# A change to a kernel

A Trainium2 kernel in raw Bass. Each change is traced through the code before it is run; then its result is given, and at the end why.

## The inputs

From the reference program:

~~~python
kernel_name = 'mk_early_fusion_d2_tok_img512_r4_6f2d3e'
~~~

The reference program's inputs, by name, type and shape:

~~~text
x: float32 [32, 1, 128, 128]
txt: float32 [32, 77, 128]
L0_tok_W1_w: float32 [128, 256]
L0_tok_W1_b: float32 [128]
L0_tok_W1_sw: float32 [128, 256]
L0_tok_W1_sb: float32 [128]
L0_tok_W2_w: float32 [128, 256]
L0_tok_W2_b: float32 [128]
L0_tok_W2_sw: float32 [128, 256]
L0_tok_W2_sb: float32 [128]
L0_tok_W3_w: float32 [128, 128]
L0_tok_W3_b: float32 [128]
L0_tok_eps_in1: float32 [256]
L0_tok_eps_out1: float32 [128]
L0_tok_eps_in2: float32 [256]
L0_tok_eps_out2: float32 [128]
L0_attn_w_qkv: float32 [384, 128]
L0_attn_w_proj: float32 [128, 128]
L0_attn_b_proj: float32 [128]
L0_ffn_gfc1_w: float32 [128, 128]
L0_ffn_gfc1_b: float32 [128]
L0_ffn_gfc2_w: float32 [8, 128]
L0_ffn_gfc2_b: float32 [8]
L0_ffn_W1: float32 [512, 128]
L0_ffn_b1: float32 [512]
L0_ffn_W2: float32 [128, 512]
L0_ffn_b2: float32 [128]
L0_ffn_ln_g: float32 [128]
L0_ffn_ln_b: float32 [128]
L0_ffn_tv_W1: float32 [8, 512, 128]
L0_ffn_tv_b1: float32 [8, 512]
L0_ffn_tv_W2: float32 [8, 128, 512]
L0_ffn_tv_b2: float32 [8, 128]
L0_ffn_tv_ln_g: float32 [8, 128]
L0_ffn_tv_ln_b: float32 [8, 128]
L1_attn_Wq: float32 [128, 128]
L1_attn_bq: float32 [128]
L1_attn_Wk: float32 [128, 128]
L1_attn_bk: float32 [128]
L1_attn_Wv: float32 [128, 128]
L1_attn_bv: float32 [128]
L1_attn_Wp: float32 [128, 128]
L1_attn_bp: float32 [128]
L1_ffn_gate_w: float32 [8, 128]
L1_ffn_biases: float32 [8]
L1_ffn_w1: float32 [8, 128, 256]
L1_ffn_w3: float32 [8, 128, 256]
L1_ffn_w2: float32 [8, 256, 128]
L1_ffn_sw1: float32 [128, 256]
L1_ffn_sw3: float32 [128, 256]
L1_ffn_sw2: float32 [256, 128]
~~~

## The kernel

This version passes the check below. Parts that the changes do not touch are left out, as marked.

~~~python
from contextlib import ExitStack
import concourse.bass as bass
from concourse import mybir
P = 128
B, NP_, NT, D = 32, 64, 77, 128
N = NP_ + NT
T = B * N
NTAIL = N - P
CH = 376
NCH = T // CH
SUB = 94
NSUB = CH // SUB
# ... lines 13 to 15 left out
E = 8
F = 512
HID = 256
# ... lines 19 to 24 left out
ACT = mybir.ActivationFunctionType
AX = mybir.AxisListType.X
F32 = mybir.dt.float32
F32R = mybir.dt.float32r
CONST = {}
_at = 0
for _name, _n in (("ident", 128), ("centre", 128), ("average", 128), ("pos", NP_), ("jmask", 8),
                  ("hmask", H), ("vmask", 128), ("tmask", HT), ("dsel", NTAIL), ("rep", 72),
                  ("rank", E), ("select", E * 128)):
    CONST[_name] = (_at, _n)
    _at += _n
NCONST = _at
VECS = ["W1_b", "W1_sb", "W2_b", "W2_sb", "eps_out1", "eps_out2", "W3_b", "b_proj", "gfc1_b", "b2",
        "ln_g", "ln_b", "bq", "bk", "bv", "bp", "b1n", "b2n", "eo1", "eo2", "lng", "lnb", "bpn",
        "eps", "tmp0", "tmp1"]
VEC = {n: i for i, n in enumerate(VECS)}
SLOT = {n: i for i, n in enumerate(["W3", "gfc1", "proj", "v0", "Wq", "Wk", "Wv", "Wp",
# ... lines 42 to 48 stand in the diff
def reuse(eng, sem, u, depth):
    if is_known(u):
        if u >= depth:
            eng.wait_ge(sem, u - depth + 1)
    else:
        eng.wait_ge(sem, u - depth + 1)
def reuse3(eng, sem, u):
    if not is_known(u) or u >= 2:
        eng.wait_ge(sem, u * 3 - 3)
def run_steps(eng, units, lag, body, head):
    total = units + lag
    rounds = (units - head) // 2
    for t in range(head):
        body(t, t % 2)
    with eng.Fori(0, rounds) as i:
        for r in range(2):
            body(i * 2 + (head + r), r)
    for t in range(head + 2 * rounds, total):
        body(t, t % 2)
def live(t, k, units):
    return not is_known(t) or 0 <= t - k < units
def early_fusion(nc, x, txt, tok, attn0, ffn, attn1, moe, const, out, stop=99):
    with ExitStack() as ctx:
# ... lines 72 to 74 left out
        def S(name):
            if name not in sems:
                sems[name] = ctx.enter_context(nc.semaphore(name))
            return sems[name]
# ... lines 79 to 81 left out
        bank = [ps[0][:, :], ps[1][:, :]] + [ps3a[:, i, :] for i in range(3)] + [ps3b[:, i, :] for i in range(3)]
# ... lines 83 to 121 left out
        a_v = take(2 * 2 * P).rearrange("p (k m n) -> p k m n", k=2, m=2)
# ... lines 123 to 138 left out
        wparts = sb("wparts", [P, 2, 3 * (E + 1) * HID], F32R)
        ln_late = sb("ln_late", [P, 4, CH])
        middle = ctx.enter_context(ExitStack())
        wraw_e = sb("wraw_e", [P, 3 * (E + 1) * HID], scope=middle)
        m_w1, m_w3, m_w2 = (wraw_e[:, i * (E + 1) * HID:(i + 1) * (E + 1) * HID] for i in range(3))
# ... lines 144 to 178 left out
        m_c40 = sb("m_c40", [P, NCH * NSUB, KC], scope=router)
        router.close()
        m_cb = sb("m_cb", [P, 2, CH])
        m_a = sb("m_a", [P, 3, CH])
        m_g = sb("m_g", [P, 3, CH])
        m_hf = sb("m_hf", [P, 3, CH])
        m_hh = sb("m_hh", [P, 3, CH], F32R)
        m_hl = sb("m_hl", [P, 3, CH], F32R)
        m_f = sb("m_f", [P, CH])
        m_o = sb("m_o", [P, NSUB, D])
        def expert(part, kind, e, k):
            at = (kind * (E + 1) + e) * HID + k * P
            return wparts[:, part, at:at + P]
        def chunk(buf, c, n=CH):
            return buf[:, bass.ds(c * n, n)]
        def sample(buf, b):
            return buf[:, bass.ds(b * N, N)]
# ... lines 196 to 201 stand in the diff
            v = w2m[:, :, :].rearrange("p b (k j g) -> p g k j b", k=4, j=8)
            return v[:, bass.ds(c * 2 + s // 2, 1), 2 * (s % 2):2 * (s % 2) + 2].rearrange("p a k j b -> p (a k) j b")
        def gate_hidden(t):
            return hbuf[:, t % 4 // 2, 2 * (t % 2):2 * (t % 2) + 2, :]
        def merged_bias(b, k):
            return w1m[:, bass.ds(b, 1), F + k]
        turns = []
        for t in range(2):
            for k in range(2):
                for half in range(2):
                    turns.append((f"x{t}", [(xq[:, t, 4 * half + i, k * P:(k + 1) * P], P) for i in range(4)],
                                  xT[:, k, t * 1024:(t + 1) * 1024].rearrange("p (q w) -> p w q", w=8)[:, 4 * half:4 * half + 4, :], P))
            for g in ((2, 0), (1, 3))[t]:
                rows = P if g < 3 else E
                turns.append((("n0", "n1", "noisy", "n1")[g], [(wN[0:rows, 4 * g + i, :], rows) for i in range(4)],
                              wT[:, 4 * g:4 * g + 4, 0:rows], rows))
        for g in range(8):
# ... lines 219 to 223 left out
        def _(sp):
# ... lines 225 to 236 left out
            nat = {"W3": tok["W3_w"], "gfc1": ffn["gfc1_w"], "proj": attn0["w_proj"], "v0": attn0["w_qkv"][256:384]}
            for n, a in nat.items():
                sp.dma_start(wN[:, SLOT[n], :], a).then_inc(S("nat_in"), 16)
            nat = {"Wq": attn1["Wq"], "Wk": attn1["Wk"], "Wv": attn1["Wv"], "Wp": attn1["Wp"]}
            for n, a in nat.items():
                sp.dma_start(wN[:, SLOT[n], :], a).then_inc(S("nat_in"), 16)
            for n, a in {"gfc2": ffn["gfc2_w"], "gate": moe["gate_w"], "tvg": ffn["tv_ln_g"], "tvs": ffn["tv_ln_b"]}.items():
                sp.dma_start(wN[0:E, SLOT[n], :], a).then_inc(S("nat_in"), 16)
            sp.dma_start(V("W3_b"), tok["W3_b"].unsqueeze(1)).then_inc(S("w3b_in"), 16)
            sp.dma_start(txn[0:NT, :, :], txt.rearrange("b n d -> n b d")).then_inc(S("txt_in"), 16)
            for k in range(2):
                sp.dma_start(wqk[:, k, :], attn0["w_qkv"][128 * k:128 * k + 128]).then_inc(S("vec_in"), 16)
            for n, a in {"b_proj": attn0["b_proj"], "gfc1_b": ffn["gfc1_b"], "b2": ffn["b2"], "ln_g": ffn["ln_g"],
                         "ln_b": ffn["ln_b"], "bq": attn1["bq"], "bk": attn1["bk"], "bv": attn1["bv"], "bp": attn1["bp"]}.items():
                sp.dma_start(V(n), a.unsqueeze(1)).then_inc(S("vec_in"), 16)
            sp.dma_start(cst[0:KC, first:], const[0:KC, first:]).then_inc(S("select_in"), 16)
            sp.dma_start(tvb[0:E, 0:F], ffn["tv_b1"]).then_inc(S("tvb_in"), 16)
            sp.dma_start(tvb[0:E, F:F + D], ffn["tv_b2"]).then_inc(S("tvb_in"), 16)
            sp.dma_start(tvb[E:E + 1, 0:F], ffn["b1"].unsqueeze(0)).then_inc(S("tvb_in"), 16)
# ... lines 256 to 263 stand in the diff
                def load(n, r):
                    if not (is_known(n) and n == 0):
                        sp.wait_ge(S("mg_mm"), n * 8 + (4 * r - 4))
                    at = (n * 2 + (r - 8 * w)) * 1024
                    sp.dma_start(tvc[0:64, r, :], tvr[:, bass.ds(at, 1024)]).then_inc(S(f"tv_in{r}"), 16)
                    sp.dma_start(tvc[64:72, r, :], bsr[:, bass.ds(at, 1024)]).then_inc(S(f"tv_in{r}"), 16)
                if w == 0:
                    load(0, 0)
                    load(0, 1)
                with sp.Fori(1 if w == 0 else 4, 4 if w == 0 else 8) as n:
                    for r in range(2):
                        load(n, r)
            meet(sp, "lnf")
            for i, (dst, src) in enumerate(((m_w1, "w1"), (m_w3, "w3"))):
                sp.dma_start(dst[:, 0:E, :], moe[src].rearrange("e d h -> d e h")).then_inc(S(f"moe_in{i}"), 16)
                sp.dma_start(dst[:, E, :], moe["s" + src]).then_inc(S(f"moe_in{i}"), 16)
# ... lines 280 to 287 stand in the diff
            if stop > 8:
                sp.sem_inc(S("stored"), 16)
                with sp.Fori(0, NCH) as c:
                    sp.wait_ge(S("out_copied"), c + 1)
                    sp.dma_start(o[bass.ds(c, 1)].rearrange("a p s d -> (a p) s d"), m_o[0:SUB]).then_inc(S("stored"), 16)
                sp.wait_ge(S("stored"), 16 * (NCH + 1))
            else:
                for n, v in (("tvb_in", 64), ("g9_in", 16), ("moe_in0", 32), ("moe_in1", 32), ("moe_in2", 64), ("bias_in", 16), ("select_in", 16)):
                    sp.wait_ge(S(n), v)
                sp.dma_start(out.rearrange("b n d -> (b n d)").rearrange("(p t) -> p t", p=P), hT[:, :]).then_inc(S("stored"), 16)
                sp.wait_ge(S("stored"), 16)
        def route_pe(pe, t, done):
            if 0 <= t - 1 < NCH:
                pe.wait_ge(S("r_sc"), t)
                if t >= 2:
                    pe.wait_ge(S("r_s"), t - 1)
                for s in range(NSUB):
                    mm = pe.transpose(bank[7][0:SUB, s * E:(s + 1) * E], m_sc[0:E, (t - 1) % 2, s * SUB:(s + 1) * SUB], ident[0:E, 0:E])
                mm.then_inc(S("r_tr"), 1)
            if 0 <= t < NCH:
                pe.wait_ge(S("ln_out"), done + t + 1)
                pe.matmul(bank[6][0:E, 0:CH], W("gate")[:, 0:E], chunk(xn, t), start=True, stop=True).then_inc(S("r_mm"), 1)
        def route_act(act, t):
            if 0 <= t < NCH:
# ... lines 312 to 314 left out
                act.copy(m_sc[0:E, t % 2, :], bank[6][0:E, 0:CH]).then_inc(S("r_sc"), 1)
# ... lines 316 to 319 left out
        def ln_pe(pe, name):
            done = NCH * NORMS.index(name)
            ln_a = ln_early if name in ("ln1", "ln2") else ln_late
            src = xn if name == "lnf" else hT
            follows = name == "lna"
            def body(t, r):
                if live(t, 0, NCH):
                    if t >= 4 or follows:
                        pe.wait_ge(S("ln_out"), t + (done - 3))
# ... lines 329 to 337 left out
            for t in range(NCH + 2):
                body(t, t % 4)
                if name == "lnm":
                    route_pe(pe, t - 4, done)
            if name == "lnm":
                for t in range(NCH - 2, NCH + 1):
                    route_pe(pe, t, done)
        def ln_act(act, name):
            done = NCH * NORMS.index(name)
            ln_a = ln_early if name in ("ln1", "ln2") else ln_late
            follows = name == "lna"
            def body(t, r):
                if live(t, 0, NCH):
                    act.wait_ge(S("ln_cen"), t + (done + 1))
                    if t >= 4 or follows:
                        act.wait_ge(S("ln_out"), t + (done - 3))
# ... lines 354 to 360 left out
            for t in range(NCH + 2):
                body(t, t % 4)
                if name == "lnm":
                    route_act(act, t - 4)
            if name == "lnm":
                for t in range(NCH - 2, NCH):
                    route_act(act, t)
        def ln_dve(dve, name):
            done = NCH * NORMS.index(name)
            ln_a = ln_early if name in ("ln1", "ln2") else ln_late
            def high_part(k):
                kind = slice(k * (E + 1) * HID, (k + 1) * (E + 1) * HID)
                dve.wait_ge(S(f"moe_in{k}"), 16 * (2 if k < 2 else 4))
                dve.tensor_copy(wparts[:, 0, kind], wraw_e[:, kind]).then_inc(S("w_high"), 1)
            def body(t, r):
                if name == "lnf" and t in (5, 8):
                    high_part(t // 8)
                if name == "lna" and t == 0:
                    high_part(2)
                dve.wait_ge(S("ln_rs"), t + (done + 1))
                if name != "lnf":
                    dve.tensor_tensor(chunk(xn, t), bank[r][:, 0:CH], ln_a[:, r, :], ALU.mult).then_inc(S("ln_out"), 1)
                else:
                    dve.scalar_tensor_tensor(chunk(xn, t), bank[r][:, 0:CH], V("lng"), ln_a[:, r, :], ALU.mult, ALU.mult).then_inc(S("ln_out"), 1)
                    dve.wait_ge(S("ln_out"), t + (done + 1))
                    dve.scalar_tensor_tensor(chunk(hT, t), chunk(xn, t), V("lnb"), chunk(hT, t), ALU.add, ALU.add).then_inc(S("lnf_added"), 1)
                if name == "lnm":
                    dve.wait_ge(S("ln_out"), t + (done + 1))
                    dve.tensor_copy(chunk(xh, t), chunk(xn, t)).then_inc(S("xh_ready"), 1)
            for t in range(NCH):
                body(t, t % 4)
                if name == "lnm":
                    route_dve(dve, t - 3)
            if name == "lnm":
                for t in range(NCH - 3, NCH):
                    route_dve(dve, t)
        @block.gpsimd
        def _(pool):
            pool.memset(V("eps"), LN_EPS).then_inc(S("eps_set"), 1)
            pool.memset(g9[:, B:B + 1], 1.0).then_inc(S("g9_ones"), 1)
            for c in range(4):
                pool.wait_ge(S("tok_n"), c + 1)
                pool.tensor_tensor(mish[:, c % 2, 4, :], mish[:, c % 2, 0, :], mish[:, c % 2, 2, :], ALU.mult).then_inc(S("tok_p"), 1)
# ... lines 404 to 417 stand in the diff
                def stage_w(t, r):
                    reuse(pool, S("f_y"), t, 2)
                    pool.tensor_copy(wst[:, r, F:2 * F], w2m[:, bass.ds(t, 1), :].rearrange("p a f -> p (a f)")).then_inc(S("f_w2"), 1)
                run_steps(pool, B, 0, stage_w, 2)
            meet(pool, "lnf")
            if stop > 6:
                pool.memset(b_v[:, :, :, :], 0.0).then_inc(S("b_v_zero"), 1)
            step = (E + 1) * HID
# ... lines 426 to 433 stand in the diff
                    reuse3(pool, S("b_s_done"), t)
                    pool.tensor_tensor(b_km[:, r], b_k[:, r, :].unsqueeze(1).to_broadcast([P, H, N]),
                                       C("hmask").unsqueeze(2).to_broadcast([P, H, N]), ALU.mult).then_inc(S("b_km_ready"), 1)
                if live(t, 1, B):
                    q = (r - 1) % 2
                    reuse(pool, S("b_v_done"), t - 1, 2)
                    pool.tensor_copy(b_x[:, q, :], sample(xn, t - 1))
                    pool.tensor_copy(b_xt[:, q, :].rearrange("p (h n) -> p h n", h=H),
                                     xn[:, bass.ds((t - 1) * N + P, NTAIL)].unsqueeze(1).to_broadcast([P, H, NTAIL])).then_inc(S("b_x_ready"), 1)
            if stop > 6:
                run_steps(pool, B, 1, masked_keys, 4)
            meet(pool, "lnm")
            pool.memset(m_c40[:, :, :], 0.0).then_inc(S("c40_zero"), 1)
            for c in range(NCH if stop > 7 else 0):
                pool.wait_ge(S("xh_ready"), c + 1)
                pool.tensor_tensor(chunk(xl, c), chunk(xn, c), chunk(xh, c).bitcast(F32), ALU.subtract)
            meet(pool, "moe")
            if stop > 8:
                pool.sem_inc(S("m_lo"), 3)
                def low_parts(c):
                    for v in range(UN):
                        s = v % 3
                        pool.wait_ge(S("m_hi"), c * UN + (v + 1))
                        pool.tensor_tensor(m_hl[:, s, :], m_hf[:, s, :], m_hh[:, s, :].bitcast(F32), ALU.subtract).then_inc(S("m_lo"), 1)
# ... lines 458 to 461 left out
        def _(pe):
            pe.wait_ge(S("const_in"), 16)
            pe.wait_ge(S("psum_zero"), 8)
            def turn(units):
                sources = {"x0": ("xq_ready", 1), "x1": ("xq_ready", 2), "noisy": ("noisy", 2), "n0": ("nat_in", 16 * 12),
                           "n1": ("nat_in", 16 * 12), "text": ("txt_in", 16)}
                for u in units:
                    kind, srcs, _, rows = turns[u]
                    name, count = sources[kind]
# ... lines 471 to 501 left out
            pe.wait_ge(S("turned_out"), len(X0) + len(X1))
            gate(2)
            project(0)
            value(2)
            gate(3)
            turn(TEXT[0:4])
            project(1)
            value(3)
            turn(TEXT[4:8])
            project(2)
            pe.wait_ge(S("turned_out"), len(turns))
            pe.wait_ge(S("vec_in"), 16 * 11)
            pe.matmul(bank[5][:, 0:P], wqk[:, 0, :], wqk[:, 1, :], start=True, stop=True)
            pe.matmul(bank[5][:, P:2 * P], wN[:, SLOT["v0"], :], W("proj"), start=True, stop=True)
            pe.wait_ge(S("wp_scaled"), 1)
            pe.matmul(bank[5][:, 2 * P:2 * P + 1], W("Wp"), V("bv"), start=True, stop=True).then_inc(S("wprod"), 1)
            project(3)
# ... lines 519 to 525 stand in the diff
                    reuse(pe, S("a_u_ready"), t, 1)
                    pe.matmul(bank[0][:, 0:N], pq[:, 0, :], sample(xn, t), start=True, stop=True).then_inc(S("a_u_done"), 1)
                if live(t, 3, B):
                    pe.wait_ge(S("a_a_ready"), t - 2)
                    reuse(pe, S("a_t_ready"), t - 3, 2)
                    tp = bank[5 + q]
                    pe.transpose(tp[:, 0:P], a_e[:, q, 0, 0:P], ident)
                    pe.transpose(tp[:, P:N], a_e[0:NTAIL, q, 1, 0:P], ident[0:NTAIL, 0:NTAIL])
# ... lines 534 to 539 stand in the diff
                    pe.matmul(sc[:, 0:N], a_u[:, q, 0:P], sample(xn, t - 1), start=True, stop=True)
                    pe.matmul(sc[0:NTAIL, N:2 * N], a_u[:, q, P:N], sample(xn, t - 1), start=True, stop=True, skip_group_check=True).then_inc(S("a_s_done"), 1)
                if live(t, 3, B):
                    pe.wait_ge(S("a_x_ready"), t - 2)
                    reuse(pe, S("a_v_ready"), t - 3, 1)
                    pe.matmul(bank[7][:, 0:P], a_x[:, q, 0:P], pq[:, 1, :], start=True, stop=True)
                    pe.matmul(bank[7][0:NTAIL, P:2 * P], a_x[:, q, P:N], pq[:, 1, :], start=True, stop=True, skip_group_check=True).then_inc(S("a_v_done"), 1)
                if live(t, 4, B):
                    pe.wait_ge(S("a_v_ready"), t - 3)
                    pe.wait_ge(S("a_t_ready"), t - 3)
                    reuse(pe, S("a_h"), t - 4, 2)
                    o = bank[3 + r][:, 0:N]
                    pe.matmul(o, W("v0"), sample(xn, t - 4), start=True, stop=False)
                    pe.matmul(o, a_v[:, r, 0, :], a_t[:, r, 0, :], start=False, stop=False)
                    pe.matmul(o, a_v[0:NTAIL, r, 1, :], a_t[0:NTAIL, r, 1, :], start=False, stop=True).then_inc(S("a_o_done"), 1)
            if stop > 2:
                run_steps(pe, B, 4, attn0_step, 6)
# ... lines 557 to 565 stand in the diff
                pe.matmul(bank[4][0:E, 0:B], W("gfc2")[:, 0:E], ghm[:, :], start=True, stop=True).then_inc(S("g_mm"), 1)
                pe.wait_ge(S("g9_ready"), 2)
                pe.matmul(bank[5][0:72, 0:B], C("rep", E + 1), g9[:, 0:B], start=True, stop=True).then_inc(S("grep_mm"), 1)
                pe.wait_ge(S("tvb_in"), 64)
                for k in range(5):
                    mm = pe.matmul(bank[6][:, k * B:(k + 1) * B], tvb[:, k * P:(k + 1) * P], g9[:, 0:B], start=True, stop=True, skip_group_check=True)
                mm.then_inc(S("bm_mm"), 1)
                pe.wait_ge(S("gblk_ready"), 1)
                def merge(n, r):
                    pe.wait_ge(S(f"tv_in{r}"), n * 32 + 32)
                    for s in range(4):
                        if not (is_known(n) and n == 0):
                            pe.wait_ge(S("mg_act" if s % 2 == 0 else "mg_dve"), n * 4 + (2 * r + s // 2 - 3))
                        for k in range(2):
                            mm = pe.matmul(bank[4 * r + s][:, k * 256:(k + 1) * 256], tvc[:, r, (2 * s + k) * P:(2 * s + k + 1) * P],
                                           gblk[:, :, :].rearrange("p j b -> p (j b)"), start=True, stop=True, skip_group_check=True)
                        mm.then_inc(S("mg_mm"), 1)
# ... lines 583 to 590 left out
                def ffn_step(t, r):
                    if live(t, 0, B):
                        pe.wait_ge(S("f_w1"), t + 1)
                        reuse(pe, S("f_h_act"), t, 2)
                        reuse(pe, S("f_h_dve"), t, 2)
                        for k in range(4):
                            mm = pe.matmul(bank[2 * r + k // 2][:, (k % 2) * N:(k % 2) * N + N], wst[:, r, k * P:(k + 1) * P],
                                           sample(xn, t), start=True, stop=True, skip_group_check=True)
                        mm.then_inc(S("f_mm"), 1)
                    if live(t, 1, B):
                        q = (r - 1) % 2
                        pe.wait_ge(S("f_w2"), t)
                        pe.wait_ge(S("f_h_act"), t)
                        pe.wait_ge(S("f_h_dve"), t)
                        reuse(pe, S("f_res"), t - 1, 2)
                        for k in range(4):
                            mm = pe.matmul(bank[4 + q][:, 0:N], wst[:, q, F + k * P:F + (k + 1) * P], hbuf[:, q, k, :],
                                           start=k == 0, stop=k == 3)
                        mm.then_inc(S("f_y"), 1)
                run_steps(pe, B, 1, ffn_step, 4)
            meet(pe, "lnf")
            if stop > 5:
# ... lines 613 to 619 stand in the diff
                    reuse(pe, S("b_vm_ready"), t - 2, 1)
                    if is_known(t) and 0 < t < 3:
                        pe.wait_ge(S("b_k_ready"), t)
                    xs = sample(xn, t)
                    pe.matmul(bank[0][:, 0:N], W("Wq"), xs, start=True, stop=True)
                    pe.matmul(bank[0][:, N:2 * N], W("Wk"), xs, start=True, stop=True, skip_group_check=True).then_inc(S("b_qk_done"), 1)
                if live(t, 3, B):
                    pe.wait_ge(S("b_en_ready"), t - 2)
                    pe.wait_ge(S("b_tt_ready"), t - 2)
                    reuse(pe, S("b_et_act"), t - 3, 1)
                    reuse(pe, S("b_et_dve"), t - 3, 1)
                    ee = b_e[:, q]
                    for h in range(H):
                        pe.transpose(bank[5 + h // 4][:, (h % 4) * P:(h % 4) * P + P], ee[:, h, 0:P], ident)
                    pe.transpose(bank[7][:, 0:HT], ee[0:HT, 8, 0:P], ident[0:HT, 0:HT])
                    pe.transpose(bank[7][0:HT, HT:HT + P], b_ek[:, q, :], ident)
                    pe.matmul(bank[7][0:HT, HT + P:HT + N], b_tt[0:HT, q, :], C("dsel", HT), start=True, stop=True, skip_group_check=True).then_inc(S("b_t_done"), 1)
                if live(t, 4, B):
# ... lines 638 to 643 stand in the diff
                        if not (is_known(t) and t == 1):
                            pe.wait_ge(S("b_e_ready"), (t - 2) * 3 + (g + 1))
                        n = 3 if g < 2 else 2
                        mm = pe.matmul(ps3a[:, g, 0:n * N], b_q[:, q, 0:P], b_km[:, q, 3 * g:3 * g + n, :].rearrange("p h n -> p (h n)"), start=True, stop=True)
                        if g == 2:
                            mm = pe.matmul(ps3a[0:HT, 2, 2 * N:3 * N], b_qm[:, q].rearrange("p h n -> p (h n)"), b_k[:, q, :], start=True, stop=True, skip_group_check=True)
                        mm.then_inc(S("b_s_done"), 1)
                if live(t, 2, B):
                    pe.wait_ge(S("b_x_ready"), t - 1)
                    pe.wait_ge(S("b_k_ready"), min(t + 1, B) if is_known(t) else t + 1)
                    pe.matmul(bank[0][:, 0:P], b_x[:, r, 0:P], W("Wv"), start=True, stop=True)
                    pe.matmul(bank[0][0:HT, P:2 * P], b_xt[:, r, :], W("Wv"),
                              start=True, stop=True, skip_group_check=True).then_inc(S("b_v_done"), 1)
                if live(t, 3, B):
                    pe.wait_ge(S("b_et_act"), t - 2)
                    pe.wait_ge(S("b_et_dve"), t - 2)
                    pe.wait_ge(S("b_vm_ready"), t - 2)
                    reuse(pe, S("b_h"), t - 3, 1)
# ... lines 662 to 667 left out
            meet(pe, "lnm")
            if stop > 7:
                ln_pe(pe, "lnm")
# ... lines 671 to 678 left out
            meet(pe, "moe")
            if stop > 8:
# ... lines 681 to 687 left out
                def three(dst, e, kind, k, high, low, start, stop_):
                    pe.matmul(dst, expert(0, kind, e, k), high, start=start, stop=False)
                    pe.matmul(dst, expert(0, kind, e, k), low, start=False, stop=False)
                    return pe.matmul(dst, expert(1, kind, e, k), high, start=False, stop=stop_)
# ... lines 692 to 727 left out
        def _(act):
# ... lines 729 to 741 left out
            def turned(units):
                for u in units:
                    kind, srcs, dst, rows = turns[u]
                    act.wait_ge(S("turned"), u + 1)
                    act.copy(dst, bank[5 + u % 3][:, 0:len(srcs) * rows].rearrange("p (a b) -> p a b", a=len(srcs))).then_inc(S("turned_out"), 1)
# ... lines 747 to 753 left out
                act.activation(mish[:, c % 2, 1, :], mish[:, c % 2, 1, :], ACT.Exp).then_inc(S("tok_e"), 1)
            turned(X0)
            act.wait_ge(S("n_b"), 2)
            gate_bias(0)
            gate_exp(0)
            gate_bias(1)
            turned(X1)
            gate_exp(1)
            gate_bias(2)
            gate_exp(2)
            gate_bias(3)
            turned(TEXT[0:4])
            turned(TEXT[4:8])
            gate_exp(3)
            act.wait_ge(S("wprod"), 1)
            act.copy(pq[:, :, :], bank[5][:, 0:2 * P].rearrange("p (a b) -> p a b", a=2))
            act.activation(V("bpn"), bank[5][:, 2 * P:2 * P + 1], ACT.Identity, bias=V("bp"))
# ... lines 771 to 782 stand in the diff
                    reuse(act, S("a_t_done"), t - 1, 2)
# ... lines 784 to 799 stand in the diff
                    reuse(act, S("gh_sum"), t, 4)
                    act.activation(gate_hidden(t).rearrange("p a n -> p (a n)"), bank[t % 4][:, 0:GB], ACT.Relu, bias=V("gfc1_b")).then_inc(S("gh_done"), 1)
                for w in range(2):
                    with act.Fori(4 * w, 4 * w + 4) as n:
                        for r in range(2):
                            for s in (0, 2):
                                act.wait_ge(S("mg_mm"), n * 8 + (4 * r + s + 1))
                                act.copy(merged_dst(w, n * 2 + (r - 8 * w), s),
                                         bank[4 * r + s].rearrange("p (g j b) -> p g j b", g=2, j=8)).then_inc(S("mg_act"), 1)
                act.wait_ge(S("bm_copied"), 1)
                act.wait_ge(S("mg_act"), 32)
                act.wait_ge(S("mg_dve"), 32)
                def ffn_step(t, r):
                    if live(t, 0, B):
                        reuse(act, S("f_mm"), t, 2)
                        act.copy(wst[:, r, 0:F], w1m[:, bass.ds(t, 1), 0:F].rearrange("p a f -> p (a f)")).then_inc(S("f_w1"), 1)
                    if live(t, 1, B):
                        q = (r - 1) % 2
                        act.wait_ge(S("f_mm"), t)
                        reuse(act, S("f_y"), t - 1, 2)
                        act.activation(hbuf[:, q, 0, :], bank[2 * q][:, 0:N], ACT.Relu, bias=merged_bias(t - 1, 0))
                        act.activation(hbuf[:, q, 1, :], bank[2 * q][:, N:2 * N], ACT.Relu, bias=merged_bias(t - 1, 1)).then_inc(S("f_h_act"), 1)
                run_steps(act, B, 1, ffn_step, 4)
            meet(act, "lnf")
            if stop > 5:
# ... lines 825 to 831 stand in the diff
                    reuse3(act, S("b_s_done"), t)
                    act.activation(b_q[:, r, :], bank[0][:, 0:N], ACT.Identity, bias=V("bq")).then_inc(S("b_q_ready"), 1)
                    reuse(act, S("b_km_ready"), t, 2)
                    act.activation(b_k[:, r, :], bank[0][:, N:2 * N], ACT.Identity, bias=V("bk")).then_inc(S("b_k_ready"), 1)
                if live(t, 3, B):
                    act.wait_ge(S("b_t_done"), t - 2)
                    reuse(act, S("b_o_done"), t - 3, 2)
                    act.copy(b_et[:, (r - 3) % 2, 0:4, 0:P], bank[5].rearrange("p (h n) -> p h n", h=4)).then_inc(S("b_et_act"), 1)
                if live(t, 1, B):
                    q = (r - 1) % 2
                    reuse(act, S("b_t_done"), t - 1, 2)
                    for h in range(9):
                        if h % 3 == 0:
                            act.wait_ge(S("b_nm_ready"), (t - 1) * 3 + (h // 3 + 1))
                        rows = P if h < 8 else HT
                        ins = act.activation(b_e[0:rows, q, h, :], ps3a[0:rows, h // 3, (h % 3) * N:(h % 3) * N + N], ACT.Exp,
# ... lines 848 to 852 left out
            meet(act, "lnm")
            if stop > 7:
                ln_act(act, "lnm")
            if stop > 8:
# ... lines 857 to 861 left out
                act.copy(m_c40[0:SUB, :, 0:E], m_chi[0:SUB].bitcast(F32)).then_inc(S("comb"), 1)
                for c in range(0, NCH, 2):
                    act.wait_ge(S("ct_tr"), c + 1)
                    act.copy(m_ct[0:KC, c * CH:(c + 1) * CH], bank[c % 8][0:KC, 0:CH]).then_inc(S("ct0"), 1)
            meet(act, "moe")
            if stop > 8:
                act.sem_inc(S("cb_taken"), 1)
                def out_act(n):
                    act.wait_ge(S("m_tr"), n + 1)
                    act.wait_ge(S("stored"), n * 16)
                    act.copy(m_o[0:SUB], bank[7][0:SUB].rearrange("p (s d) -> p s d", s=NSUB)).then_inc(S("out_copied"), 1)
                def high_part(c, v):
                    act.wait_ge(S("m_prod"), c * UN + (v + 4))
                    act.wait_ge(S("m_y"), c * UN + (v + 1))
                    act.copy(m_hh[:, v % 3, :], m_hf[:, v % 3, :]).then_inc(S("m_hi"), 1)
                def chunk_act(c, first=False):
                    for v in range(UN):
# ... lines 879 to 888 left out
                        if v % 2 == 1 and cb < E:
                            act.wait_ge(S("cb_mm"), c * E + (cb + 1))
                            act.wait_ge(S("cb_used"), c * E + (cb + 1))
                            act.copy(m_cb[:, cb % 2, :], bank[7][:, 0:CH]).then_inc(S("cb_taken"), 1)
# ... lines 893 to 900 left out
        def _(dve):
# ... lines 902 to 945 left out
                dve.wait_ge(S("tok_r"), c + 1)
                dve.tensor_tensor(m[:, 4, :], m[:, 4, :], m[:, 3, :], ALU.mult).then_inc(S("tok_q"), 1)
                dve.wait_ge(S("tok_q"), c + 1)
                dve.wait_ge(S("tok_v"), c + 1)
                dve.scalar_tensor_tensor(tokx[:, c % 2, :], bank[2 * (c % 2) + 1], V("b2n"), m[:, 4, :], ALU.add, ALU.mult).then_inc(S("tok_x"), 1)
                if c == 1:
                    dve.wait_ge(S("turned_out"), len(X0) + len(X1))
                    dve.tensor_scalar(W("Wp"), W("Wp"), D ** -0.5, None, ALU.mult).then_inc(S("wp_scaled"), 1)
            dve.wait_ge(S("vec_in"), 16 * 11)
            for k, (v, n) in enumerate((("ln_g", "lng"), ("ln_b", "lnb"))):
                dve.tensor_scalar(tvln[:, k, :], W("tvg" if k == 0 else "tvs")[:, 0:E], V(v), None, ALU.subtract).then_inc(S("ln_d"), 1)
                dve.wait_ge(S("ln_d"), 3 * k + 1)
                dve.tensor_reduce(V(n), tvln[:, k, :], AX, ALU.add).then_inc(S("ln_d"), 1)
                dve.wait_ge(S("ln_d"), 3 * k + 2)
                dve.tensor_scalar(V(n), V(n), LN_MERGE, V(v), ALU.mult, ALU.add).then_inc(S("ln_d"), 1)
            to_stream(3)
# ... lines 962 to 968 stand in the diff
                    dve.reciprocal(a_m[:, r, 4:5], a_m[:, r, 2:3]).then_inc(S("a_r"), 1)
                    dve.reciprocal(a_m[0:NTAIL, r, 5:6], a_m[0:NTAIL, r, 3:4]).then_inc(S("a_rt"), 1)
                    dve.wait_ge(S("a_r"), t - 1)
                    dve.tensor_scalar(a_e[:, r, 0, :], a_e[:, r, 0, :], a_m[:, r, 4:5], None, ALU.mult)
                    dve.wait_ge(S("a_rt"), t - 1)
                    dve.tensor_scalar(a_e[0:NTAIL, r, 1, :], a_e[0:NTAIL, r, 1, :], a_m[0:NTAIL, r, 5:6], None, ALU.mult).then_inc(S("a_a_ready"), 1)
                if live(t, 1, B):
                    q = (r - 1) % 2
                    dve.wait_ge(S("a_s_done"), t)
                    reuse(dve, S("a_e_ready"), t - 1, 2)
                    dve.tensor_reduce(a_m[:, q, 0:2], bank[1 + q][:, 0:2 * N].rearrange("p (a n) -> p a n", a=2), AX, ALU.max, negate=True).then_inc(S("a_mx"), 1)
                    dve.wait_ge(S("a_mx"), t)
                    dve.tensor_scalar(a_m[:, q, 0:2], a_m[:, q, 0:2], D ** -0.5, None, ALU.mult).then_inc(S("a_m_ready"), 1)
                if live(t, 3, B):
                    q = (r - 3) % 2
                    dve.wait_ge(S("a_t_done"), t - 2)
                    reuse(dve, S("a_o_done"), t - 3, 2)
                    dve.tensor_copy(a_t[:, q].rearrange("p m n -> p (m n)"), bank[5 + q][:, 0:2 * N]).then_inc(S("a_t_ready"), 1)
                if live(t, 4, B):
                    dve.wait_ge(S("a_o_done"), t - 3)
                    dve.scalar_tensor_tensor(sample(hT, t - 4), bank[3 + r][:, 0:N], V("b_proj"), sample(hT, t - 4), ALU.add, ALU.add).then_inc(S("a_h"), 1)
            if stop > 2:
                run_steps(dve, B, 4, attn0_step, 6)
# ... lines 992 to 998 stand in the diff
                    dve.tensor_reduce(ghm[:, 2 * t:2 * t + 2], gate_hidden(t), AX, ALU.add).then_inc(S("gh_sum"), 1)
                dve.wait_ge(S("g9_in"), 16)
                dve.wait_ge(S("g_mm"), 1)
                dve.memset(g9[:, 0:B], 1.0).then_inc(S("g9_ready"), 1)
                dve.wait_ge(S("g9_ready"), 1)
                dve.tensor_scalar(g9[0:E, 0:B], bank[4][0:E, 0:B], 1.0 / N, g9[0:E, B:B + 1], ALU.mult, ALU.add).then_inc(S("g9_ready"), 1)
                dve.wait_ge(S("grep_mm"), 1)
                dve.tensor_copy(gcol[:, :], bank[5][0:72, 0:B]).then_inc(S("gcol_ready"), 1)
                dve.wait_ge(S("gcol_ready"), 1)
                dve.tensor_tensor(gblk[0:72, :, :], gcol[:, :].unsqueeze(1).to_broadcast([72, 8, B]),
                                  C("jmask", 72).unsqueeze(2).to_broadcast([72, 8, B]), ALU.mult).then_inc(S("gblk_ready"), 1)
                dve.wait_ge(S("bm_mm"), 1)
                dve.tensor_copy(w1m[:, :, F:F + 5].rearrange("p b k -> p k b"), bank[6][:, 0:5 * B].rearrange("p (k b) -> p k b", k=5)).then_inc(S("bm_copied"), 1)
                for w in range(2):
                    with dve.Fori(4 * w, 4 * w + 4) as n:
                        for r in range(2):
# ... lines 1015 to 1017 left out
                                                bank[4 * r + s].rearrange("p (g j b) -> p g j b", g=2, j=8)).then_inc(S("mg_dve"), 1)
                dve.wait_ge(S("mg_dve"), 32)
                dve.wait_ge(S("mg_act"), 32)
                def ffn_step(t, r):
                    if live(t, 0, B):
                        dve.wait_ge(S("f_mm"), t + 1)
                        reuse(dve, S("f_y"), t, 2)
                        for k in (2, 3):
                            ins = dve.tensor_scalar(hbuf[:, r, k, :], bank[2 * r + 1][:, (k - 2) * N:(k - 1) * N], merged_bias(t, k), 0.0, ALU.add, ALU.max)
                        ins.then_inc(S("f_h_dve"), 1)
                    if live(t, 1, B):
                        q = (r - 1) % 2
                        dve.wait_ge(S("f_y"), t)
                        dve.scalar_tensor_tensor(sample(xn, t - 1), bank[4 + q][:, 0:N], merged_bias(t - 1, 4), sample(xn, t - 1), ALU.add, ALU.add).then_inc(S("f_res"), 1)
                run_steps(dve, B, 1, ffn_step, 4)
            meet(dve, "lnf")
            if stop > 5:
# ... lines 1035 to 1041 stand in the diff
                    dve.wait_ge(S("b_e_ready"), t * 3 - 3)
                    dve.reciprocal(b_r[:, r, 0:8], b_s[:, r, 0:8]).then_inc(S("b_r1"), 1)
                    dve.reciprocal(b_r[0:HT, r, 8:9], b_s[0:HT, r, 8:9]).then_inc(S("b_r2"), 1)
                    dve.wait_ge(S("b_r1"), t - 1)
                    dve.tensor_tensor(b_ek[:, r, :].rearrange("p (h n) -> p h n", h=H), b_e[:, r, 0:8, P:N], b_r[:, r, 0:8].unsqueeze(2).to_broadcast([P, H, NTAIL]), ALU.mult)
                if live(t, 3, B):
                    dve.wait_ge(S("b_t_done"), t - 2)
                    reuse(dve, S("b_o_done"), t - 3, 2)
                    dve.tensor_copy(b_et[:, q, 4:8, 0:P], bank[6].rearrange("p (h n) -> p h n", h=4))
                    dve.tensor_copy(b_et[:, q, :, P:N], bank[7][:, 0:HT].rearrange("p (h n) -> p h n", h=H))
                    dve.tensor_copy(b_ett[0:HT, q, :], bank[7][0:HT, HT:HT + N]).then_inc(S("b_et_dve"), 1)
                if live(t, 4, B):
                    dve.wait_ge(S("b_y_done"), t - 3)
                    dve.scalar_tensor_tensor(sample(hT, t - 4), bank[1][:, 256:256 + N], V("bpn"), sample(hT, t - 4), ALU.add, ALU.add).then_inc(S("b_h"), 1)
                if live(t, 1, B):
                    for g in range(3):
                        dve.wait_ge(S("b_s_done"), (t - 1) * 3 + (g + 1))
                        dve.tensor_reduce(b_nm[:, q, 3 * g:3 * g + 3], ps3a[:, g, 0:3 * N].rearrange("p (h n) -> p h n", h=3), AX, ALU.max, negate=True).then_inc(S("b_nm_ready"), 1)
                if live(t, 2, B):
                    dve.wait_ge(S("b_v_done"), t - 1)
                    reuse(dve, S("b_o_done"), t - 2, 2)
# ... lines 1063 to 1076 left out
                if live(t, 3, B):
                    dve.wait_ge(S("b_o_done"), t - 2)
                    reuse(dve, S("b_y_done"), t - 3, 2)
# ... lines 1080 to 1083 left out
            meet(dve, "lnm")
            dve.wait_ge(S("select_in"), 16)
            dve.tensor_copy(selr[0:KC, :], C("select", KC))
            if stop > 7:
                ln_dve(dve, "lnm")
            if stop > 8:
# ... lines 1090 to 1153 left out
                dve.tensor_tensor(m_c40[0:SUB, :, 32:32 + E], tmp, chi.bitcast(F32), ALU.subtract).then_inc(S("comb"), 1)
# ... lines 1155 to 1157 left out
            meet(dve, "moe")
# ... lines 1159 to 1195 left out
        at, n = CONST[name]
# ... lines 1197 to 1221 left out
def kernel(**inputs):
# ... lines 1223 to 1228 left out
    for name in _INS:
        a = _np.ascontiguousarray(inputs[name])
        arrays[f"in_{name}_dram"] = a
        args[name] = nc.dram_tensor(f"in_{name}_dram", a.shape, _mybir.dt.from_np(a.dtype), kind="ExternalInput").ap()
    arrays["shape_constants"] = shape_constants(_np)
    const = nc.dram_tensor("shape_constants", (P, NCONST), F32, kind="ExternalInput").ap()
    out = nc.dram_tensor("out_0_dram", (B, N, D), F32, kind="ExternalOutput").ap()
# ... lines 1236 to 1238 left out
~~~

## The check

Each version is built for the chip and then run in the instruction-level simulator with its race detector on. The run must end, and the outputs must be finite and agree with the reference within bounds. A version can fail by a data race, a semaphore race, a deadlock, NaN or inf, wrong values, a read of memory that it has not written, or a refusal by the build. The simulator fills memory that was never written with NaN and refuses most reads of bytes that still belong to an earlier tile.

## Change 1, to the kernel above

~~~diff
--- before.py
+++ after.py
@@ -42,7 +42,7 @@
                                     "n1a", "n1b", "n2a", "n2b", "gfc2", "gate", "tvg", "tvs"])}
 UN = 2 * (E + 1)
 ORDER = [E] + list(range(E))
-PHASES = ["ln1", "attn0", "ln2", "ffn", "lnf", "attn1", "lnm", "moe"]
+PHASES = ["ln1", "ln2", "lnf", "lnm", "moe"]
 NORMS = ["ln1", "ln2", "lnf", "lna", "lnm"]
 def is_known(u):
     return isinstance(u, int)
@@ -196,6 +196,8 @@
         def meet(eng, phase):
             eng.drain().then_inc(S("phases_met"), 1)
             eng.wait_ge(S("phases_met"), 5 * (PHASES.index(phase) + 1))
+        def normed(eng, name, chunks):
+            eng.wait_ge(S("ln_out"), NCH * NORMS.index(name) + chunks)
         def merged_dst(w, c, s):
             if w == 0:
                 return w1m[:, :, 0:F].rearrange("p b (j g) -> p g j b", j=8)[:, bass.ds(c * 8 + 2 * s, 2)]
@@ -256,8 +258,9 @@
             sp.dma_start(tvb[E:E + 1, F:F + D], ffn["b2"].unsqueeze(0)).then_inc(S("tvb_in"), 16)
             sp.wait_ge(S("g9_ones"), 1)
             sp.dma_start(g9[0:E, B:B + 1], ffn["gfc2_b"].unsqueeze(1)).then_inc(S("g9_in"), 16)
-            for ph in ("ln1", "attn0", "ln2", "ffn"):
+            for ph in ("ln1", "ln2"):
                 meet(sp, ph)
+            sp.wait_ge(S("tvc_zero"), 2)
             for w, (tv, base) in enumerate((("tv_W1", "W1"), ("tv_W2", "W2")) if stop > 4 else ()):
                 tvr = ffn[tv].rearrange("e (j g) c -> (e j) (g c)", j=8)
                 bsr = ffn[base].rearrange("(j g) c -> j (g c)", j=8)
@@ -280,8 +283,7 @@
             for k in range(2):
                 sp.dma_start(m_w2[:, 0:E, k, :], moe["w2"].rearrange("e (k h) d -> k h e d", k=2)[k]).then_inc(S("moe_in2"), 16)
                 sp.dma_start(m_w2[:, E, k, :], moe["sw2"].rearrange("(k h) d -> k h d", k=2)[k]).then_inc(S("moe_in2"), 16)
-            for ph in ("attn1", "lnm"):
-                meet(sp, ph)
+            meet(sp, "lnm")
             sp.dma_start(m_bias[0:SUB, :], moe["biases"].unsqueeze(0).to_broadcast([SUB, E])).then_inc(S("bias_in"), 16)
             meet(sp, "moe")
             o = out.rearrange("b n d -> (b n) d").rearrange("(c s p) d -> c p s d", s=NSUB, p=SUB)
@@ -404,14 +406,14 @@
             meet(pool, "ln1")
             pool.memset(tvc[64:P, :, :], 0.0).then_inc(S("tvc_zero"), 1)
             pool.memset(gblk[64:P, :, :], 0.0).then_inc(S("tvc_zero"), 1)
-            meet(pool, "attn0")
+            pool.wait_ge(S("tvc_zero"), 2)
+            normed(pool, "ln1", NCH)
             def stage0(t, r):
                 reuse(pool, S("a_v_done"), t, 2)
                 pool.tensor_copy(a_x[:, r, :], sample(xn, t)).then_inc(S("a_x_ready"), 1)
             if stop > 2:
                 run_steps(pool, B, 0, stage0, 2)
-            for ph in ("ln2", "ffn"):
-                meet(pool, ph)
+            meet(pool, "ln2")
             if stop > 4:
                 pool.wait_ge(S("mg_act"), 32)
                 pool.wait_ge(S("mg_dve"), 32)
@@ -426,8 +428,9 @@
             for k in range(3):
                 kind = slice(k * step, (k + 1) * step)
                 pool.wait_ge(S("w_high"), k + 1)
-                pool.tensor_tensor(wparts[:, 1, kind], wraw_e[:, kind], wparts[:, 0, kind].bitcast(F32), ALU.subtract)
-            meet(pool, "attn1")
+                pool.tensor_tensor(wparts[:, 1, kind], wraw_e[:, kind], wparts[:, 0, kind].bitcast(F32), ALU.subtract).then_inc(S("w_low"), 1)
+            pool.wait_ge(S("w_low"), 3)
+            normed(pool, "lna", NCH)
             def masked_keys(t, r):
                 if live(t, 0, B):
                     pool.wait_ge(S("b_k_ready"), t + 1)
@@ -519,7 +522,7 @@
             meet(pe, "ln1")
             if stop > 1:
                 ln_pe(pe, "ln1")
-            meet(pe, "attn0")
+            normed(pe, "ln1", 9)
             def attn0_step(t, r):
                 q = (r - 1) % 2
                 if live(t, 0, B):
@@ -534,6 +537,8 @@
                     pe.transpose(tp[0:NTAIL, N:N + P], a_e[:, q, 0, P:N], ident)
                     pe.transpose(tp[0:NTAIL, N + P:2 * N], a_e[0:NTAIL, q, 1, P:N], ident[0:NTAIL, 0:NTAIL]).then_inc(S("a_t_done"), 1)
                 if live(t, 1, B):
+                    if is_known(t) and t == 1:
+                        normed(pe, "ln1", NCH)
                     pe.wait_ge(S("a_u_ready"), t)
                     reuse(pe, S("a_e_ready"), t - 1, 2)
                     sc = bank[1 + q]
@@ -557,9 +562,10 @@
             meet(pe, "ln2")
             if stop > 3:
                 ln_pe(pe, "ln2")
-            meet(pe, "ffn")
             if stop > 4:
                 for t in range(B // 2):
+                    if t < 4:
+                        normed(pe, "ln2", 9 + t)
                     reuse(pe, S("gh_done"), t, 4)
                     pe.matmul(bank[t % 4][:, 0:GB], W("gfc1"), chunk(xn, t, GB), start=True, stop=True).then_inc(S("gh_mm"), 1)
                 pe.wait_ge(S("gh_sum"), B // 2)
@@ -613,7 +619,7 @@
                 ln_pe(pe, "lnf")
             if stop > 6:
                 ln_pe(pe, "lna")
-            meet(pe, "attn1")
+            normed(pe, "lna", 9)
             def attn1_step(t, r):
                 q = (r - 1) % 2
                 if live(t, 0, B):
@@ -638,6 +644,8 @@
                     pe.wait_ge(S("b_o_ready"), t - 3)
                     pe.matmul(bank[1][:, 256:256 + N], W("Wp"), b_o[:, r, :], start=True, stop=True).then_inc(S("b_y_done"), 1)
                 if live(t, 1, B):
+                    if is_known(t) and t == 1:
+                        normed(pe, "lna", NCH)
                     pe.wait_ge(S("b_km_ready"), t)
                     pe.wait_ge(S("b_qm_ready"), t)
                     for g in range(3):
@@ -771,12 +779,15 @@
             meet(act, "ln1")
             if stop > 1:
                 ln_act(act, "ln1")
-            meet(act, "attn0")
             def attn0_step(t, r):
                 if live(t, 0, B):
                     act.wait_ge(S("a_u_done"), t + 1)
                     reuse(act, S("a_s_done"), t, 2)
                     act.copy(a_u[:, r, :], bank[0][:, 0:N]).then_inc(S("a_u_ready"), 1)
+                if live(t, 3, B):
+                    act.wait_ge(S("a_v_done"), t - 2)
+                    reuse(act, S("a_o_done"), t - 3, 2)
+                    act.copy(a_v[:, (r - 3) % 2].rearrange("p m n -> p (m n)"), bank[7][:, 0:2 * P]).then_inc(S("a_v_ready"), 1)
                 if live(t, 1, B):
                     q = (r - 1) % 2
                     act.wait_ge(S("a_m_ready"), t)
@@ -784,16 +795,11 @@
                     act.activation(a_e[:, q, 0, :], bank[1 + q][:, 0:N], ACT.Exp, bias=a_m[:, q, 0:1], scale=D ** -0.5, accum_out=a_m[:, q, 2:3])
                     act.activation(a_e[0:NTAIL, q, 1, :], bank[1 + q][0:NTAIL, N:2 * N], ACT.Exp, bias=a_m[0:NTAIL, q, 1:2], scale=D ** -0.5,
                                    accum_out=a_m[0:NTAIL, q, 3:4]).then_inc(S("a_e_ready"), 1)
-                if live(t, 3, B):
-                    act.wait_ge(S("a_v_done"), t - 2)
-                    reuse(act, S("a_o_done"), t - 3, 2)
-                    act.copy(a_v[:, (r - 3) % 2].rearrange("p m n -> p (m n)"), bank[7][:, 0:2 * P]).then_inc(S("a_v_ready"), 1)
             if stop > 2:
                 run_steps(act, B, 3, attn0_step, 4)
             meet(act, "ln2")
             if stop > 3:
                 ln_act(act, "ln2")
-            meet(act, "ffn")
             if stop > 4:
                 for t in range(B // 2):
                     act.wait_ge(S("gh_mm"), t + 1)
@@ -825,7 +831,6 @@
                 ln_act(act, "lnf")
             if stop > 6:
                 ln_act(act, "lna")
-            meet(act, "attn1")
             def attn1_step(t, r):
                 if live(t, 0, B):
                     act.wait_ge(S("b_qk_done"), t + 1)
@@ -962,7 +967,6 @@
             meet(dve, "ln1")
             if stop > 1:
                 ln_dve(dve, "ln1")
-            meet(dve, "attn0")
             def attn0_step(t, r):
                 if live(t, 2, B):
                     dve.wait_ge(S("a_e_ready"), t - 1)
@@ -992,7 +996,6 @@
             meet(dve, "ln2")
             if stop > 3:
                 ln_dve(dve, "ln2")
-            meet(dve, "ffn")
             if stop > 4:
                 for t in range(B // 2):
                     dve.wait_ge(S("gh_done"), t + 1)
@@ -1035,7 +1038,6 @@
                 ln_dve(dve, "lnf")
             if stop > 6:
                 ln_dve(dve, "lna")
-            meet(dve, "attn1")
             def attn1_step(t, r):
                 q = (r - 1) % 2
                 if live(t, 2, B):
~~~

### Trace

1. Hunks in order.
 - `PHASES` drops attn0, ffn and attn1. Semaphore: phases_met.
 - New `normed`: a wait on ln_out.
 - sp: meets ln1 and ln2, then waits tvc_zero 2. Its tvc loads move earlier; the attn1 meet goes.
 - pool: waits tvc_zero 2 and normed ln1 12 before a_x; ffn meet goes; w_low is added, with normed lna 12.
 - pe: normed ln1 9, then 12 at t == 1; normed ln2 9+t before gfc1; normed lna 9, then 12.
 - act: three meets go; the a_v copy (bank 7) moves ahead of the Exp.
 - dve: three meets go.

2. Barrier arithmetic. `meet` waits for 5·(index+1): ln1 5, ln2 10, lnf 15, lnm 20, moe 25. sp meets ln1, ln2 (loop), lnf, lnm, moe. pool does ln1, ln2, lnf, lnm, moe, and pe, act and dve do the same. No removed name remains in a printed call. No engine can add to the next phase before all five arrived, so every target needs all five drains.

3. Sizes. T = 32·141 = 4512 and NCH = 4512/376 = 12. Bases in ln_out are ln1 0, ln2 12, lnf 24, lna 36. Only dve increments ln_out, once per chunk, on its strict FIFO, so each value names one chunk.

4. PE enters attn0 at ln_out 9. Does t=0 hit a bank still being read? dve reads `bank[r]` with r = t%4, so chunk 8 used bank 0 and its multiply is the ninth increment. PE writes `bank[0][:, 0:N]`. Chunks 9, 10 and 11 sit in banks 1, 2 and 3, with no bank 0 access left. `sample(xn, 0)` is columns 0 to 140, inside chunk 0. At t=1 bank 0 is rewritten after a_u_ready 1, reading columns 141 to 281, still chunk 0. Only then come the scores into bank 1+q, after `normed(pe, "ln1", NCH)`. The head is 6, so t == 1 is a Python integer and the guard is emitted. Transposes into 5 and 6 start at t=3. ACT's statistics for chunk 11 precede ln_rs 12, which precedes ln_out 12, so banks 4 to 7 are free whichever the unseen lines use.

5. pool in attn0. `stage0` reads all samples of xn and writes a_x; `normed(pool, "ln1", NCH)` puts it after the twelfth write. ACT writes a_u after a_u_done 1, possibly while dve still reads ln_early for chunks 9 to 11. Whether a_u shares bytes with ln_early is in left-out lines; nothing printed shows sharing.

6. dve's hT update in attn0 follows a_o_done, which follows the t=1 wait for ln_out 12, so every ln1 read of hT by PE is past.

7. The moved a_v copy: can ACT now block something it must feed? ACT step t waits a_v_done t-2, made by PE step t. For that PE needs a_a_ready t-2 (dve step t-1, needing a_e_ready t-2 from ACT step t-2), a_u_ready t (ACT step t-1), a_e_ready t-2, and a_x_ready t-2 (pool, needing a_v_done t-4). It also needs a_v_ready t-3 from ACT step t-1. None comes from ACT step t after the new position. By numbers at t=3: PE needs a_a_ready 1 and a_u_ready 3, both from before; a_v_done becomes 1 and ACT copies. ACT's other wait is a_o_done ≥ t-4, from PE step t-1. At t=10: 6, from PE step 9. In the tail at t=34, live(3) is unit 31, waiting a_v_done 32, a_o_done 30; both arrive. The Exp waits a_m_ready t, which dve makes from PE step t, and a_t_done t-2, which PE issued before its scores. No cycle.

8. a_v slots. Unit t-3 uses `(r - 3) % 2`; the previous owner t-5 is finished at a_o_done t-4, which is the wait printed. Bank 7 is guarded by depth 1 on a_v_ready as before.

9. tvc. sp now loads rows 0 to 71 during ln2 rather than after it. The memset of `tvc[64:P]` overlaps rows 64 to 71; `sp.wait_ge(S("tvc_zero"), 2)` requires both memsets. Could ln2's buffers share tvc's bytes? The memset already ran beside ln1, which uses the same ln_early, and its zeros had to survive attn0, so neither shares partitions 64 up. dve's gblk write comes after pool's ln2 drain.

10. ffn gate. GB = 4512/16 = 282. PE at t=0..3 waits ln_out 21, 22, 23, 24, freeing banks 0, 1, 2, 3 exactly (chunks 8 to 11). Reads reach column 1127 by t=3, chunk 2. From t=4 all chunks are written. Banks 4, 5, 6 are used after gh_sum 16. dve's later residual on xn follows f_y, hence ln_out 24. Pool's wst copy still waits mg_act and mg_dve 32. ACT writes hbuf while ln_early may be read for chunks 9 to 11; the allocation is not shown.

11. attn1. PE waits 45: lna's chunk 8 is out of bank 0. t=0 and t=1 write only bank 0 for q and k; ps3a (banks 2 to 4) is written in live(t,1) after ln_out 48. Later units start at t=2. pool reads xn after 48. dve's hT update follows b_y_done, after all of lna.

12. b_v zeroing. Was the attn1 meet its only ordering with dve's b_v writes? dve's unit waits b_v_done, PE's b_v_done waits b_x_ready, and that comes from Pool after the memset and after `pool.wait_ge(S("w_low"), 3)`. The memset precedes those subtracts in Pool's queue. The GPSIMD page of the Trainium skill warns that cores do not wait for each other between Pool instructions, but an instruction's semaphore fires only when all eight cores finish, and each core takes its work in order. So w_low 3 implies that every core finished the memset.

13. wraw_e and wparts. w_low is three increments from one engine with a wait for all three. PE's reads of wparts come after lnm and moe meets. ACT may write b_q and b_k with the third subtract pending; whether those share wraw_e is unseen, though b_v is zeroed while wraw_e is being filled, so b buffers and wraw_e coexist at least there.

14. Weighing. No printed line gives a deadlock, a bank clash or an ambiguous wait. The riskiest new access is PE's bank 0 write with chunks 9 to 11 unfinished, closed by `normed(pe, "ln1", 9)` and the t == 1 wait. What remains is possible byte sharing in left-out allocations, which would appear as a data race. The version is forecast to pass.

Verdict before the run: it passes the check (chance of passing: 84 in 100).

### Result

The version passed the check.

## Why change 1 passed

A near version failed with a data race:

~~~text
RaceCondition: Serialization hazard (Pool instruction with Q7 core 0 writing SBUF partitions 64-79 then Pool instruction with Q7 core 4 writing SBUF partitions 64-79): the earlier instruction is Pool instruction #13 and engine Pool is only synchronized with Pool instructions through #11 when the current instruction issues; two Q7 cores both reading, or both writing, the same 16 SBUF partitions at the same time can corrupt data and hang the Pool engine (seen on trn2 hardware). Make the Pool engine wait for the earlier instruction's completion before it issues the current one.
Earlier instruction:
[cut]
~~~

From that version to this one:

~~~diff
--- before.py
+++ after.py
@@ -407,4 +407,5 @@
             pool.memset(tvc[64:P, :, :], 0.0).then_inc(S("tvc_zero"), 1)
             pool.memset(gblk[64:P, :, :], 0.0).then_inc(S("tvc_zero"), 1)
+            pool.wait_ge(S("tvc_zero"), 2)
             normed(pool, "ln1", NCH)
             def stage0(t, r):
@@ -428,5 +429,6 @@
                 kind = slice(k * step, (k + 1) * step)
                 pool.wait_ge(S("w_high"), k + 1)
-                pool.tensor_tensor(wparts[:, 1, kind], wraw_e[:, kind], wparts[:, 0, kind].bitcast(F32), ALU.subtract)
+                pool.tensor_tensor(wparts[:, 1, kind], wraw_e[:, kind], wparts[:, 0, kind].bitcast(F32), ALU.subtract).then_inc(S("w_low"), 1)
+            pool.wait_ge(S("w_low"), 3)
             normed(pool, "lna", NCH)
             def masked_keys(t, r):
~~~

The tightest spot is Pool's passage from the two zeroing memsets to `stage0`. `pool.memset(tvc[64:P, :, :], 0.0)` and `pool.memset(gblk[64:P, :, :], 0.0)` start at partition 64, so core 0 writes 64-79. `pool.tensor_copy(a_x[:, r, :], sample(xn, t))` starts at 0, so core 4 writes 64-79.

In the passing kernel `meet(pool, "attn0")` stood between them, and its `eng.drain()` and barrier wait separated them. The change removes that meet. `normed(pool, "ln1", NCH)` waits on `ln_out`, which only dve increments; it says nothing about Pool's memsets. `pool.wait_ge(S("tvc_zero"), 2)` replaces the lost protection, since both memsets increment that semaphore on completion and nothing else printed does.

The near version lacks that line. Its message gives exactly this shape: core 0, then core 4, both writing 64-79, with Pool instruction #13 unfinished and synchronisation only through #11. The pair is not named; likely #13 is the `gblk` memset and the later one the first `a_x` copy.

The rule comes from the message: two Q7 cores may not both write the same 16 partitions at once, even in different buffers. The Trainium skill's GPSIMD page supports the ordering half: consecutive Pool instructions are no barrier between cores, and a completion wait is needed.

On a chip. No chip run of this version is shown, and a pass in the simulator leaves that open.

The trace in hindsight. The bank and barrier risks were closed by steps 2, 4, 7, 10 and 11, and the numbers recount: `ln_out` 9 and 12, 21 to 24, 45 and 48, `a_v_done` 32 with `a_o_done` 30 at t=34. 

The riskiest place was passed over. Step 5 checked `stage0` only against dve's writes of xn. Step 9 credited `tvc_zero` only to sp's loads. Step 12 raised Pool core ordering, but only for the `b_v` memset. None compared the start partitions 64 and 0, and step 14 named bank 0 instead.

Steps 5, 10 and 13 left byte sharing open in left-out allocations; the clean run settles that for the simulator only.

To carry over. When a barrier with a drain is removed from the Pool queue, compare the start partitions of the Pool instructions on either side; if different Q7 cores touch the same 16 partitions, look for a wait on the earlier Pool instruction's own completion, since a wait on another engine's semaphore need not imply it.
